# A change to a kernel

A Trainium2 kernel in raw Bass. Each change is traced through the code before it is run; then its result is given, and at the end why.

## The inputs

From the reference program:

~~~python
kernel_name = 'mk_adaln_d2_jaxref_r8_0a9a56'
~~~

The reference program's inputs, by name, type and shape:

~~~text
L0_attn_x: float32 [4, 512, 128]
L0_attn_Wqkv: float32 [384, 128]
L0_attn_Wout: float32 [128, 128]
L0_attn_bout: float32 [128]
L0_ffn_rms_w: float32 [128]
L0_ffn_gate_w: float32 [8, 128]
L0_ffn_W1: float32 [8, 128, 512]
L0_ffn_b1: float32 [8, 512]
L0_ffn_W2: float32 [8, 512, 128]
L0_ffn_b2: float32 [8, 128]
L0_c: float32 [4, 128]
L0_wmod: float32 [128, 768]
L1_attn_past_states: float32 [2, 1, 256, 128]
L1_attn_Wq: float32 [128, 128]
L1_attn_bq: float32 [128]
L1_attn_Wk: float32 [128, 128]
L1_attn_bk: float32 [128]
L1_attn_Wv: float32 [128, 128]
L1_attn_bv: float32 [128]
L1_attn_Wo: float32 [128, 128]
L1_attn_bo: float32 [128]
L1_attn_Wrq: float32 [128, 128]
L1_attn_brq: float32 [128]
L1_attn_Wrk: float32 [128, 128]
L1_attn_brk: float32 [128]
L1_attn_Wrv: float32 [128, 128]
L1_attn_brv: float32 [128]
L1_attn_Wg: float32 [256, 128]
L1_attn_bg: float32 [128]
L1_ffn_Wg: float32 [128, 8]
L1_ffn_W1: float32 [8, 128, 512]
L1_ffn_W3: float32 [8, 128, 512]
L1_ffn_W2: float32 [8, 512, 128]
L1_c: float32 [4, 128]
L1_wmod: float32 [128, 768]
~~~

## The kernel

This version passes the check below. Parts that the changes do not touch are left out, as marked.

~~~python
from contextlib import ExitStack
import concourse.bass as bass
from concourse import mybir
F32 = mybir.dt.float32
F32R = mybir.dt.float32r
BF16 = mybir.dt.bfloat16
I32 = mybir.dt.int32
U32 = mybir.dt.uint32
ALU = mybir.AluOpType
ACT = mybir.ActivationFunctionType
# ... lines 11 to 17 stand in the diff
BR = {"qkv": (0, 384), "o0": (384, 128), "o1": (512, 128), "rq": (640, 128), "rkv": (768, 256), "g": (1024, 128)}
# ... lines 19 to 26 stand in the diff
GROUP_OF = tuple(tuple(g for q in range(3) for g in range(len(GROUPS[l])) if q in GROUPS[l][g]) for l in range(2))
ROWS = tuple(tuple(sum(TILES_OF[q] for q in qs) for qs in GROUPS[l]) for l in range(2))
FULL = tuple((128 * 2 * sum(TILES_OF[:q + 1]) - 127 * E + 127) // 128 for q in range(2))
MOST = (128 * 2 * sum(TILES_OF) + 127 * E) // 128
OLD = (128 * 2 * sum(TILES_OF[:2]) + 127 * E) // 128 - FULL[1]
SLOTS = (tuple(n + E - 1 for n in ROWS[0]), (FULL[0], FULL[1] - FULL[0], MOST - FULL[1]))
OFF = (0, FULL[0], FULL[1])
PER, SPARE = 16, 24
# ... lines 35 to 40 left out
ROW = 132
ST_TAKES = ("mT",)
CLAMPED = "VectorE has bounded the numbers by the last expert or tile before it writes them"
LAG = 2
# ... lines 45 to 51 stand in the diff
ZERO_PARTS = [(0, g, j) for g in range(2) for j in range(0, SLOTS[0][g], 8)] + [(1, 0, E * PER + j) for j in range(0, SPARE, 8)]
L0_UNITS = [("L0", b, b, g) for b in range(NB) for g in range(4)]
L1_SEQ = [("self", 0), ("self", 1), ("rec", 0), ("self", 2), ("rec", 1), ("self", 3), ("rec", 2), ("rec", 3)]
L1_UNITS = [(kind, k, b, g) for k, (kind, b) in enumerate(L1_SEQ) for g in range(4)]
# ... lines 56 to 67 stand in the diff
def in_turn(*gens):
    for g in gens:
        yield from g
def slow(g):
    for _ in g:
# ... lines 73 to 91 left out
def xs_loads(l, c):
    return sum(chunk_tiles(1, k) if l else 1 for k in range(c % 4, c + 1, 4))
# ... lines 94 to 102 stand in the diff
    return next((m for m in range(n - 1, -1, -1) if weight_set(l, m) == weight_set(l, n)), None)
def v_at(g):
    return VG * g - 16 * (g % 2)
def plan():
    order, flags = [], set()
    def do(*phase):
        order.append(phase)
# ... lines 110 to 118 left out
    def prep_qkv(l, b, k):
        do("xh", l, b)
        yield from wait(2)
        do("hT", l, b)
        yield
# ... lines 124 to 130 stand in the diff
            for b in range(NB):
                do("scb", l, b)
# ... lines 133 to 147 left out
        for what in ("Va1", "Kbd2"):
# ... lines 149 to 158 left out
    def qprep(l, u, unit):
        do("ldq", l, u)
        yield
    def front(l, u, unit):
# ... lines 163 to 175 left out
        yield from wait(AFTER_MAX[l])
        do("mT", l, u)
        flags.add(("shifted", l, u))
# ... lines 179 to 185 stand in the diff
            if l == 0:
                for j in range(4):
# ... lines 188 to 212 left out
    def epi0(b):
        do("oT0", b)
        yield
        do("proj0", b)
        if b < 3:
            yield
# ... lines 219 to 234 stand in the diff
        do("gate", b)
        yield
        do("half", b)
# ... lines 238 to 245 left out
    def token_rows(l, b):
        gap = 1 if b == 3 else 2
        yield from ln_stats(f"rows{l}{b}", [b], gap)
        for part in ("rows", "rowsC", "rowsS"):
            do(part, l, b)
            if b < 3 or part == "rowsS":
                yield
        if l == 0:
            do("rms", b)
            yield
            do("rmsum", b)
            yield from wait(gap + 3 if b < 3 else gap)
            do("rmsrec", b)
        yield from wait(3)
        do("rowsT", l, b)
        yield from wait(2 if b < 3 else 1)
        do("logits", l, b)
        yield
    def route(l, q):
# ... lines 265 to 309 left out
        for ph in chain:
# ... lines 311 to 360 left out
        ns, tiles, chunks, where = SLOTS[l][0], TILES[l], CHUNKS[l], CHUNK_OF[l]
# ... lines 362 to 405 left out
    def leftovers():
        for q in (1, 2):
            for n in range(TILES_OF[q]):
                do("gather", 0, q, n)
                yield from wait(2)
        for b in (2, 3):
            yield from wait(6)
            yield from slow(combine(0, b))
        for t in range(4):
            yield
            do("clearRV", t)
            do("clearkst", t)
        do("past1")
    def prep_next():
        while ("sum", 0, 0) not in flags:
            yield
        yield from ln_stats("next", [0], 3)
        do("xh", 1, 0)
# ... lines 424 to 433 stand in the diff
    def past_prep():
        do("past0")
        yield
        do("pastT")
        yield
        for t in range(4):
            do("pastkv", t)
            yield
        do("past2")
    def past_keys():
        for g in range(4):
            do("pastK", g)
            yield from wait((6, 14, 4, 4)[g])
    def modulation(b):
        do("modsgn", 1, b)
        yield
# ... lines 450 to 455 stand in the diff
        hops = (wait(n) for n in HOPS)
        do("oTr", b, k)
        yield from next(hops)
# ... lines 459 to 505 left out
    def wiping():
        for k in range(E):
            do("wipe", k)
            yield from wait(16)
    def pipeline(l, units, prep, fast):
        starts = {}
# ... lines 512 to 518 stand in the diff
            starts.setdefault(step, []).append(slow(g))
        for step, g in fast:
            starts.setdefault(step, []).append(g)
        play(starts)
# ... lines 523 to 532 left out
    do("clear", "Kbd0")
    do("clear", "Kbd1")
# ... lines 535 to 548 stand in the diff
             + [(at["ln", b], ln_stats(f"b{b}", [b], 2)) for b in range(1, NB)] + [(6, constants())],
             [(0, clearing()), (at["route", 0], in_turn(token_rows(0, 0), token_rows(0, 1), route(0, 0))),
              (at["route", 1], in_turn(epi0(2), token_rows(0, 2), route(0, 1))), (at["first"], first_tokens(0)),
              (at["experts"], experts(0)),
# ... lines 553 to 569 stand in the diff
                                 (at["route", 1], in_turn(token_rows(1, 2), route(1, 1))),
# ... lines 571 to 579 stand in the diff
    return ph[0] in ST_TAKES
class Waits:
    def __init__(self, eng):
        self.eng, self.had = eng, {}
    def wait_ge(self, s, v):
        if v > self.had.get(s.name, 0):
            self.eng.wait_ge(s, v)
            self.had[s.name] = v
def program(nc, d):
    with ExitStack() as ctx:
        base = (nc.sbuf_base + 63) // 64 * 64
        top = [base]
        def sem(name):
            return ctx.enter_context(nc.semaphore(name))
        def at(name, shape, dt, off):
            return nc.alloc_sbuf_tensor_at(name, shape, dt, offset=off)
# ... lines 596 to 608 left out
        ident = sb("ident", [128, 128])
# ... lines 610 to 617 stand in the diff
        back8, marks16 = iotas[:, 0:E], iotas[:, 8:24]
        rowno = iotas[:, 64:88]
        mask_off = top[0]
# ... lines 621 to 625 left out
        wo = [sb("wo0", [128, 128])]
        wqkv1_off = top[0]
        wqkv.append(sb("wqkv1", [128, 384]))
        wo.append(sb("wo1", [128, 128]))
# ... lines 630 to 634 left out
        wrq = sb("wrq", [128, 128])
        wrkv = sb("wrkv", [128, 256])
        wg = sb("wg", [128, 2, 128])
# ... lines 638 to 652 left out
        RKT = at("RKT", [128, 4, 512], F32R, fw0)
        QK0 = top[0]
# ... lines 655 to 666 stand in the diff
        Et = [sb(f"Et{i}", [128, 2, 512]) for i in range(4)]
        rv0 = top[0]
# ... lines 669 to 673 left out
        hT = sb("hT", [128, 512])
# ... lines 675 to 682 left out
        oT = sb("oT", [128, 512])
        outs0 = top[0]
        outs = [sb(f"outs{i}", [128, 512]) for i in range(2)]
        kst = at("kst", [128, 4, 512], F32, outs0)
        outT0 = top[0]
        outT = [sb(f"outT{i}", [128, 512]) for i in range(2)]
# ... lines 689 to 704 left out
        ffns = []
# ... lines 706 to 804 left out
        Xd1 = nc.dram_tensor("Xd1", ((E * PER + SPARE) * 128, ROW), F32, kind="Internal").ap()
        Yd = [nc.dram_tensor(f"Yd0{g}", (SLOTS[0][g] * 128, D), F32, kind="Internal").ap() for g in range(2)]
        Dq = [nc.dram_tensor(f"Dq{i}", (H, 32, 512), F32, kind="Internal").ap() for i in range(2)]
        Dk = [nc.dram_tensor(f"Dk{i}", (H, 32, 512), F32, kind="Internal").ap() for i in range(2)]
# ... lines 809 to 813 left out
        units = [L0_UNITS, L1_UNITS]
        def number(*names):
            return {ph: n for n, ph in enumerate(ph for ph in order if ph[0] in names)}
        def before(ph, *names):
            return sum(p[0] in names for p in order[:spot_of[ph]])
# ... lines 819 to 835 left out
        n_split = number("split")
        n_ksplit = {ph: n for n, ph in enumerate(p for p in order if p[0] == "split" and (p[1] == 0 or L1_SEQ[p[3]][0] == "self"))}
# ... lines 838 to 840 left out
        L1_KEYS = [u for u, unit in enumerate(L1_UNITS) if unit[0] != "rec"]
        def earlier(ph, names, same):
            return next((p for p in order[:spot_of[ph]][::-1] if p[0] in names and same(p)), None)
# ... lines 844 to 856 stand in the diff
            return k_staged, 48 * (n_ksplit["split", l, (k, L1_SEQ[k][1])[l], k] + 1)
        def has_keys(l, k):
            return l == 0 or L1_SEQ[k][0] == "self"
# ... lines 860 to 871 stand in the diff
        def filled(ph):
            return n_misc[ph] + 1
        def taken(ph):
            return (dve_took, n_dve[ph] + 1) if by_vector(ph) else (act_took, n_act[ph] + 1)
# ... lines 876 to 887 stand in the diff
        q_high, k_high, q_low, k_low = sem("q_high"), sem("k_high"), sem("q_low"), sem("k_low")
        xs_in = [[sem(f"xs_in{l}{i}") for i in range(4)] for l in range(2)]
        y_stored = [[sem(f"y_stored{l}{i}") for i in range(4)] for l in range(2)]
        scattered = [[sem(f"scattered{l}{g}") for g in range(len(SLOTS[l]))] for l in range(2)]
        gathered = [[sem(f"gathered{l}{b}") for b in range(NB)] for l in range(2)]
        out_stored = sem("out_stored")
        misc_full, act_took, dve_took = sem("misc_full"), sem("act_took"), sem("dve_took")
        mx_full, mx_red = sem("mx_full"), sem("mx_red")
        st_full, exp_done = sem("st_full"), sem("exp_done")
        pv_half, pvs_done = sem("pv_half"), sem("pvs_done")
        hid1_full, hid3_full, y_full = sem("hid1_full"), sem("hid3_full"), sem("y_full")
        silu_done, h_done, y_out = sem("silu_done"), sem("h_done"), sem("y_out")
# ... lines 900 to 903 left out
        norm_done, res_done, comb_done = sem("norm_done"), sem("res_done"), sem("comb_done")
# ... lines 905 to 908 left out
        dve_step, pool_step = sem("dve_step"), sem("pool_step")
        rows_set, squares_done = sem("rows_set"), sem("squares_done")
        z_mc, z_v, z_kbd, z_ones, z_zero = sem("z_mc"), sem("z_v"), sem("z_kbd"), sem("z_ones"), sem("z_zero")
# ... lines 912 to 948 left out
        L0_TILES = len(TILES[0])
# ... lines 950 to 954 left out
        def _(e):
            sp = Waits(e)
            def load(key, out, src):
                e.dma_start(out, src).then_inc(ld[key], 16)
            for ph in order:
                what, a = ph[0], ph[1:]
                if what == "begin":
                    load("x0", x[:, 0:4, :], d["x"][0].rearrange("(t p) n -> p t n", p=128))
                    load("id", ident[:, :], d["ident"])
                    load("brow", brf[:, :], d["brow"])
                    load("cols2", cols2[:, :], d["cols2"])
                    for i in range(2):
# ... lines 967 to 995 stand in the diff
                    n = q_no(l, u)
                    sp.wait_ge(ld[f"rows{k % 2}"], 32)
                    sp.wait_ge(*q_stored(l, k))
                    if n >= NQ:
                        l_, u_ = (0, n - NQ) if n - NQ < 16 else (1, n - NQ - 16)
                        sp.wait_ge(st_full, n_st["st", l_, u_, 3, 3] + 1)
                    if l and 0 < u < NQ:
                        sp.wait_ge(y_full, before(("between",), "output"))
                        sp.wait_ge(comb_done, before(("between",), "combine"))
# ... lines 1005 to 1008 left out
                elif what == "ldk":
                    l, u = a
                    kind, k, b, g = units[l][u]
                    slot = n_ksplit["split", l, b, k] % 2
                    sp.wait_ge(ld[f"rows{slot}"], 32)
                    sp.wait_ge(*k_stored(l, k))
                    if l == 0:
                        if u >= 3:
                            sp.wait_ge(st_full, n_st["st", 0, u - 3, 3, 3] + 1)
                        else:
                            sp.wait_ge(z_kbd, u + 1)
                        for j in range(4):
                            e.dma_start(Kbd[u % 3][32 * j:32 * j + 32, j, :].bitcast(F32), Dk[slot][4 * g + j, :, :]
# ... lines 1022 to 1037 stand in the diff
                    e.dma_start(xh[:, :].rearrange("p (s n) -> p s n", s=4),
                                d["past"].rearrange("q o (c p) n -> p (q o c) n", p=128)).then_inc(ld["past"], 16)
                elif what == "loadx":
# ... lines 1041 to 1043 left out
                    for part in range(g + 1) if l else (g,):
                        sp.wait_ge(scattered[l][part], 16 * ROWS[l][part] * (l + 1))
                    if c % 4 >= 2 or c % 4 and l == 0:
                        sp.wait_ge(pv_half, FFN_PV[l])
# ... lines 1048 to 1056 left out
                    _, ids = nc.values_load_multi_w_load_instructions(
                        ffns[1].ids[0:1, OFF[g] + j:OFF[g] + j + m], engines=[mybir.EngineType.SP], min_val=0,
                        max_val=E * PER + SPARE - 1)
                    for t in range(m):
                        rows = Xd1.rearrange("(s p) n -> p s n", p=128)[:, bass.ds(ids[t], 1), :]
# ... lines 1062 to 1082 left out
            def settle(ins):
                nonlocal steps
                ins.then_inc(pool_step, 1)
                steps += 1
                pool.wait_ge(pool_step, steps)
# ... lines 1088 to 1257 left out
        def _(e):
# ... lines 1259 to 1264 left out
            def load(key, out, src):
                e.dma_start(out, src).then_inc(ld[key], 16)
            def evict(ph, out, func=ACT.Copy, **kw):
                act.wait_ge(misc_full, filled(ph))
                e.activation(out, bank(ph)[:, :], func, **kw).then_inc(act_took, 1)
            for ph in order:
                what, a = ph[0], ph[1:]
# ... lines 1272 to 1277 stand in the diff
                    act.wait_ge(ld["wqkv0"], 16)
                    load("mask", maskw[:, :], d["mask"])
                    load("wm0r", wmod[0][:, 256:768], d["wmod0"][:, 256:768])
# ... lines 1281 to 1296 left out
                elif what == "zeros":
# ... lines 1298 to 1300 left out
                    wide = (D, ROW)[l]
                    e.dma_start((Xd1 if l else Xd0[g]).rearrange("(s p) n -> p s n", p=128)[:, j:j + m, :],
                                zero[:, 0:wide].unsqueeze(1).broadcast_to([128, m, wide])).then_inc(zeroed[l], 16)
                elif what == "wipe":
                    k, = a
                    blank, rows = 128 * E * PER, 128 * PER
# ... lines 1307 to 1321 left out
                elif what == "w1":
                    act.wait_ge(pv_half, 2 * before(ph, "pv"))
                    act.wait_ge(misc_full, before(ph, *MISC))
                    act.wait_ge(comb_done, before(ph, "combine"))
# ... lines 1326 to 1336 stand in the diff
                    if n:
                        act.wait_ge(q_staged, 48 * n)
                    if l == 0:
                        evict(ph, Xq[:, :])
                    else:
                        act.wait_ge(ld["bcol"], 16)
# ... lines 1343 to 1367 left out
                elif what == "mT":
                    l, u = a
                    rows = 64 if units[l][u][0] == "rec" else 32
# ... lines 1371 to 1376 left out
                elif what == "st":
                    l, u, c, j = a
                    s = n_st[ph]
                    q0 = 128 * c if l == 0 else 0
# ... lines 1381 to 1383 left out
                    e.activation(Et[s // 2 % 4][:, j % 2, q0:512], bank(ph)[:, q0:512], ACT.Exp,
                                 scale=SCALE).then_inc(exp_done, 1)
# ... lines 1386 to 1399 left out
                elif what == "outs":
                    b, = a
                    if b >= 2:
                        act.wait_ge(blend_done, n_blend["blend", b - 2, L1_SEQ.index(("rec", b - 2))] + 1)
                    else:
                        act.wait_ge(misc_full, filled(("pastK", 3)))
                    evict(ph, outs[b % 2][:, :])
                elif what == "outT":
# ... lines 1408 to 1414 stand in the diff
                    l, b = a
                    gone = oT_let_go(ph)
                    if gone is not None:
                        act.wait_ge(gone[0], gone[1])
                    if l == 0:
                        act.wait_ge(ld["rms"], 16)
# ... lines 1421 to 1508 left out
        def _(e):
# ... lines 1510 to 1518 left out
            def turn(src, n=4):
                for t in range(n):
                    ins = nc.tensor.transpose(bank(ph)[:, t * 128:(t + 1) * 128], src(t), ident[:, :])
                ins.then_inc(misc_full, 1)
# ... lines 1523 to 1538 left out
            for ph in order:
# ... lines 1540 to 1546 left out
                if what == "modcol":
                    l, = a
                    pe.wait_ge(sc_done, 1)
                    pe.wait_ge(ld[f"wm{l}"], 16)
                    for i in range(2):
                        ins = nc.tensor.matmul(bank(ph)[:, 4 * i:4 * i + 4], wmod[l][:, i * 128:(i + 1) * 128],
                                               sc[:, 4 * l:4 * l + 4], start=True, stop=True)
# ... lines 1554 to 1559 stand in the diff
                    l, b = a
                    pe.wait_ge(scb_done, n_scb["scb", l, b] + 1)
                    pe.wait_ge(ld[("wm0r", "wm1")[l]], 16)
                    nc.tensor.matmul(bank(ph)[:, :], scb[:, 4 * l + b, :], wmod[l][:, 256:768],
                                     start=True, stop=True).then_inc(misc_full, 1)
                elif what == "hT":
                    l, b = a
# ... lines 1567 to 1572 stand in the diff
                    pe.wait_ge(ld[f"wqkv{l}"], 16)
                    n0 = 0 if what == "pq" else 128
                    nc.tensor.matmul(bank(ph)[:, :], wqkv[l][:, n0:n0 + 128], hT[:, :], start=True, stop=True).then_inc(misc_full, 1)
# ... lines 1576 to 1587 left out
                elif what == "mT":
                    l, u = a
                    pe.wait_ge(mcol_done, n_mcol["mcol", l, u] + 1)
                    nc.tensor.transpose(bank(ph)[:, 0:128], Mc[l][u % 2][:, :], ident[:, :]).then_inc(misc_full, 1)
                elif what == "mx":
                    l, u, t, j = a
                    kind, k, b, g = units[l][u]
                    n = 128 * (t + 1) if l == 0 else 512
                    r = slice(32 * j, 32 * j + 32) if l else slice(0, 128)
                    pe.wait_ge(*q_ready(l, u))
                    if kind == "rec":
# ... lines 1599 to 1605 stand in the diff
                elif what == "st":
                    l, u, c, j = a
# ... lines 1608 to 1614 stand in the diff
                elif what in ("pva", "pv"):
                    l, u, c = a
                    kind, k, b, g = units[l][u]
                    rec = kind == "rec"
                    cols = slice(128 * c, 512) if l == 0 else slice(0, 256) if what == "pva" else slice(256, 512)
                    first, done = c == 0 and (rec or g % 2 == 0), c == 3 and (rec or g % 2 == 1)
                    if first:
                        pe.wait_ge(pvs_done, before(ph, "fin"))
# ... lines 1623 to 1651 left out
                elif what == "proj0":
                    pe.wait_ge(*taken(("oT0", a[0])))
                    pe.wait_ge(ld["wo0"], 16)
                    project([oT], [wo[0][:, :]], "o0")
                elif what == "outs":
                    b, = a
                    pe.wait_ge(*taken(("oT1", b, L1_SEQ.index(("self", b)))))
                    pe.wait_ge(ld["wo1"], 16)
# ... lines 1660 to 1667 stand in the diff
                    pe.wait_ge(ld["wrq"], 16)
                    nc.tensor.matmul(bank(ph)[:, :], wrq[:, :], outT[b % 2][:, :], start=True, stop=True).then_inc(misc_full, 1)
                elif what == "gate":
                    b, = a
                    pe.wait_ge(*taken(("oTr", b, L1_SEQ.index(("rec", b)))))
                    pe.wait_ge(ld["wg"], 16)
# ... lines 1674 to 1769 left out
        def _(e):
# ... lines 1771 to 1773 left out
            def step(ins):
                nonlocal steps
                ins.then_inc(dve_step, 1)
                steps += 1
            def settle():
                dve.wait_ge(dve_step, steps)
# ... lines 1780 to 1787 left out
            def high(dst, src):
                return e.tensor_scalar(dst.bitcast(I32), src.bitcast(I32), HI, None, ALU.bitwise_and)
# ... lines 1790 to 1796 left out
            for ph in order:
# ... lines 1798 to 1872 left out
                elif what == "hT" and by_vector(ph):
                    l, b = a
                    hT_free(ph)
                    dve.wait_ge(modcol_done, l + 1)
# ... lines 1877 to 1882 stand in the diff
                    dve.wait_ge(*taken(("pq", l, b, k) if has_keys(l, k) else ("rq", b, k)))
                    if n:
                        dve.wait_ge(q_staged, 48 * n)
                        high(hq[:, :], Xq[:, :]).then_inc(q_high, 1)
                    else:
                        high(hq[:, :], Xq[:, :]).then_inc(q_high, 1)
                        dve.wait_ge(q_high, 1)
                        e.tensor_tensor(Xq[:, :], Xq[:, :], hq[:, :], ALU.subtract).then_inc(q_low, 1)
# ... lines 1891 to 1900 left out
                elif what == "mx":
                    l, u, t, j = a
                    kind, k, b, g = units[l][u]
# ... lines 1904 to 2074 left out
                        e.tensor_tensor(r["both"][:, :, :], r["hot0"][:, :, :], r["hot1"][:, :, :], ALU.add).then_inc(hot_done, 1)
# ... lines 2076 to 2087 left out
                    e.tensor_copy(r["rank"][:, :, :], bank(ph)[:, 0:8 * nt].rearrange("p (n e) -> p n e", e=E)).then_inc(dve_took, 1)
# ... lines 2089 to 2100 left out
                    step(e.tensor_tensor(r["rank"][:, :, :], r["rank"][:, :, :], r["carry"][:, :, 0:nt].rearrange("p e n -> p n e"), ALU.add))
# ... lines 2102 to 2399 left out
def kernel(**inputs):
# ... lines 2401 to 2409 left out
    arrays = {
# ... lines 2411 to 2417 left out
        "iotas": np.tile(np.concatenate([8 - np.arange(8), 128 * np.arange(16), np.arange(40), 128 * np.arange(24) + 1]).astype(np.float32), (128, 1))
        + (np.arange(88)[None, :] >= 64).astype(np.float32) * q[:, None].astype(np.float32),
# ... lines 2420 to 2426 stand in the diff
        "b2": np.tile(a["L0_ffn_b2"].reshape(1, -1), (128, 1)),
        "wqkv0": a["L0_attn_Wqkv"].T,
# ... lines 2429 to 2439 left out
        "gatew1": a["L1_ffn_Wg"],
        "L1W1": a["L1_ffn_W1"],
# ... lines 2442 to 2447 stand in the diff
        host["in_" + name] = np.ascontiguousarray(v)
        aps[name] = nc.dram_tensor("in_" + name, v.shape, mybir.dt.from_np(v.dtype), kind="ExternalInput").ap()
# ... lines 2450 to 2453 left out
~~~

## The check

Each version is built for the chip and then run in the instruction-level simulator with its race detector on. The run must end, and the outputs must be finite and agree with the reference within bounds. A version can fail by a data race, a semaphore race, a deadlock, NaN or inf, wrong values, a read of memory that it has not written, or a refusal by the build. The simulator fills memory that was never written with NaN and refuses most reads of bytes that still belong to an earlier tile.

## Change 1, to the kernel above

~~~diff
--- before.py
+++ after.py
@@ -11,7 +11,7 @@
 AX = mybir.AxisListType
 NB, NT, D, H, DH = 4, 16, 128, 16, 8
 F, E = 512, 8
-NQ = 4
+NQ, NK = 4, 4
 SCALE = DH ** -0.5
 HI = -4096
 VG, VW = 144, 576
@@ -19,8 +19,8 @@
 NBR = 1152
 NW, LEAD = 5, 3
 NRING, NST = 4, 3
-KPREP, QPREP, FRONT, BACK = (3, 4), 0, (10, 12), (34, 36)
-AFTER_MAX, FINISH = (2, 3), (2, 5)
+KPREP, QPREP, FRONT, BACK = (3, 1), (0, 2), (10, 12), (35, 40)
+AFTER_MAX, FINISH = (2, 2), (2, 3)
 PARTS = ((0, 1), (2,), (3,))
 TILES_OF = tuple(4 * len(bs) for bs in PARTS)
 GROUPS = (((0,), (1, 2)), ((0,), (1,), (2,)))
@@ -45,7 +45,7 @@
 HOPS = (1, 1, 0, 2, 0, 0, 1, 3, 0, 0, 1, 1, 1, 0)
 SENDS = (1, 1, 1)
 LAST_USE = (15, 27)
-WARM = (8, 6, 3, 24)
+WARM = (8, 6, 3, 12, 14)
 EARLY = tuple(range(1, NW))
 AHEAD = ()
 NA, NF = len(AHEAD), 4
@@ -56,12 +56,12 @@
 TILES = [[(g, j) for g in range(len(SLOTS[l])) for j in range(SLOTS[l][g])] for l in range(2)]
 CHUNKS = [[(g, j) for g in range(len(SLOTS[l])) for j in range(0, SLOTS[l][g], 4)] for l in range(2)]
 CHUNK_OF = [{(g, j): (CHUNKS[l].index((g, j // 4 * 4)), j % 4) for g, j in TILES[l]} for l in range(2)]
-STEPS0 = {("qkv", 1): 40, ("qkv", 2): 104, ("qkv", 3): 168, ("epi", 0): 106, ("epi", 1): 170, ("ln", 1): 16, ("ln", 2): 72,
+STEPS0 = {("qkv", 1): 34, ("qkv", 2): 98, ("qkv", 3): 162, ("epi", 0): 106, ("epi", 1): 170, ("ln", 1): 16, ("ln", 2): 72,
           ("ln", 3): 136, ("route", 0): 186, ("route", 1): 234, ("route", 2): 296, "first": 240, "experts": 295, "next": 296}
-STEPS1 = {("self", 1): 41, ("rec", 0): 111, ("self", 2): 169, ("rec", 1): 239, ("self", 3): 297, ("rec", 2): 367, ("rec", 3): 431,
+STEPS1 = {("self", 1): 35, ("rec", 0): 112, ("self", 2): 163, ("rec", 1): 239, ("self", 3): 291, ("rec", 2): 367, ("rec", 3): 434,
           ("blend", 0): 263, ("blend", 1): 391, ("blend", 2): 503, ("rows", 0): 331, ("route", 0): 406, ("route", 1): 522,
-          ("route", 2): 556, "weights": 424, "past": 59, ("ln", 1): 22, ("ln", 2): 148, ("ln", 3): 276, ("mod", 0): 100,
-          ("mod", 1): 124, ("mod", 2): 148, ("mod", 3): 172, "wipe": 60, "keys": 92, "first": 480, "experts": 550}
+          ("route", 2): 560, "weights": 430, "weights2": 250, "past": 59, ("ln", 1): 22, ("ln", 2): 148, ("ln", 3): 276, ("mod", 0): 100,
+          ("mod", 1): 124, ("mod", 2): 148, ("mod", 3): 172, "wipe": 60, "keys": 84, "first": 480, "experts": 554}
 def wait(n):
     for _ in range(n):
         yield
@@ -94,9 +94,7 @@
 def ones_ahead(ph):
     if ph[0] != "mx" or ph[1] == 0:
         return 0
-    if ph[2] < 2:
-        return 2 if ph[4] % 2 == 0 else 0
-    return 0
+    return (3, 1)[ph[2]] if ph[2] < 2 and ph[4] % 2 == 0 else 0
 def weight_set(l, n):
     return n % NW if l == 0 or n < NF else (0, 1, 4, 2, 3)[(n - NF) % NW]
 def had_set(l, n):
@@ -124,7 +122,11 @@
         for what in ("pq", "pk", "vp", "split"):
             do(what, l, b, k)
             yield
-        do("stage", l, b, k)
+        yield from stage(l, b, k)
+    def stage(l, b, k):
+        for piece in range(6 if l == 0 or L1_SEQ[k][0] == "self" else 3):
+            do("stage", l, b, k, piece)
+            yield
     def constants():
         yield from wait(6)
         for l in range(2):
@@ -179,7 +181,7 @@
         yield
         do("mput", l, u)
     def normal(l, u):
-        yield from wait(FINISH[l] if (l, u) != (1, 31) else 0)
+        yield from wait(FINISH[l] if (l, u) not in ((0, 15), (1, 31)) else 0)
         do("norm", l, u)
     def back(l, u, unit, starts, at):
         for c in range(4):
@@ -219,16 +221,17 @@
         do("add0", b)
     def epi_self(b, k, k2):
         do("oT1", b, k)
+        yield from wait(3)
+        do("outT", b)
+        yield from wait(3)
+        do("rq", b, k2)
         yield from wait(2)
+        do("split", 1, b, k2)
+        yield from wait(2)
+        for _ in stage(1, b, k2):
+            yield from wait(2)
         do("outs", b)
-        yield from wait(2)
-        do("outT", b)
-        yield from wait(2)
-        do("rq", b, k2)
         yield
-        do("split", 1, b, k2)
-        yield
-        do("stage", 1, b, k2)
     def epi_rec(b, k):
         do("oTr", b, k)
         yield
@@ -424,10 +427,12 @@
         yield from wait(2)
         do("hT", 1, 0)
         yield
-        for what in ("pq", "pk", "vp", "split"):
+        for what in ("pq", "pk", "split"):
             do(what, 1, 0, 0)
             yield
-        do("stage", 1, 0, 0)
+        do("vp", 1, 0, 0)
+        for _ in stage(1, 0, 0):
+            pass
         yield
         do("ldq", 1, 0)
         do("ldk", 1, 0)
@@ -450,6 +455,9 @@
         do("modabs", 1, b)
     def layer1_weights():
         do("w1")
+        yield
+    def layer1_weights2():
+        do("w1b")
         yield
     def last_batch():
         b, k, q, tag = 3, 7, 2, "rows13"
@@ -512,7 +520,7 @@
         for u, unit in enumerate(units):
             if u:
                 starts.setdefault(16 * u + KPREP[l], []).append(kprep(l, u, unit))
-                starts.setdefault(16 * u + QPREP, []).append(qprep(l, u, unit))
+                starts.setdefault(16 * u + QPREP[l], []).append(qprep(l, u, unit))
             starts.setdefault(16 * u + FRONT[l], []).append(front(l, u, unit))
             starts.setdefault(16 * u + BACK[l], []).append(back(l, u, unit, starts, 16 * u + BACK[l]))
         for step, g in prep:
@@ -535,14 +543,17 @@
     do("hT", 0, 0)
     do("warm", 2)
     do("brow", 1)
-    for what in ("pq", "pk", "vp", "split"):
+    do("k0")
+    do("q0")
+    for what in ("pq", "pk", "vp"):
         do(what, 0, 0, 0)
     do("warm", 3)
-    do("stage", 0, 0, 0)
+    do("k0put")
+    do("split", 0, 0, 0)
+    for _ in stage(0, 0, 0):
+        pass
     do("brow", 2)
     do("brow", 3)
-    do("ldq", 0, 0)
-    do("ldk", 0, 0)
     at = STEPS0
     pipeline(0, L0_UNITS, [(at["qkv", b], prep_qkv(0, b, b)) for b in range(1, NB)]
              + [(at["epi", b], epi0(b)) for b in range(2)]
@@ -553,17 +564,18 @@
               (at["route", 2], in_turn(epi0(3), token_rows(0, 3), route(0, 2))),
               (at["next"], prep_next())])
     do("between")
+    do("warm", 4)
     where = {s: k for k, s in enumerate(L1_SEQ)}
-    at, prep = STEPS1, []
+    at, prep, fast = STEPS1, [], []
     for k, (kind, b) in enumerate(L1_SEQ):
         if k:
-            prep.append((at[kind, b], epi_self(b, where["self", b], k) if kind == "rec" else prep_qkv(1, b, k)))
+            (fast if kind == "rec" else prep).append((at[kind, b], epi_self(b, where["self", b], k) if kind == "rec" else prep_qkv(1, b, k)))
         if kind == "rec" and b < 2:
             prep.append((at["blend", b], epi_rec(b, k)))
-    prep += [(at["rows", 0], token_rows(1, 0)), (at["weights"], layer1_weights()), (at["past"], past_prep())]
+    prep += [(at["rows", 0], token_rows(1, 0)), (at["weights"], layer1_weights()), (at["weights2"], layer1_weights2()), (at["past"], past_prep())]
     prep += [(at["ln", b], ln_stats(f"late{b}", [b], 3)) for b in range(1, NB)]
     prep += [(at["mod", b], modulation(b)) for b in range(NB)]
-    pipeline(1, L1_UNITS, prep, [(4, leftovers()), (at["wipe"], wiping()), (at["keys"], past_keys()),
+    pipeline(1, L1_UNITS, prep, fast + [(4, leftovers()), (at["wipe"], wiping()), (at["keys"], past_keys()),
                                  (at["route", 0], in_turn(slow(token_rows(1, 1)), route(1, 0))),
                                  (at["first"], first_tokens(1)), *((k, ahead(n)) for n, k in enumerate(AHEAD)),
                                  (at["blend", 2], slow(epi_rec(2, 6))),
@@ -571,9 +583,9 @@
                                  (at["experts"], experts(1)), (at["route", 2], last_batch())])
     do("end")
     return order
-MISC = {"modcol", "modrow", "hT", "pq", "pk", "vp", "mT", "norm", "oT0", "proj0", "oT1", "outs", "outT", "rq", "oTr",
+MISC = {"modcol", "modrow", "hT", "k0", "q0", "pq", "pk", "vp", "mT", "norm", "oT0", "proj0", "oT1", "outs", "outT", "rq", "oTr",
         "gate", "rowsT", "logits", "rank", "getx", "pastT", "pastkv", "pastK"}
-VECTOR_TAKES = {"modcol", "norm", "proj0", "logits", "rank", "pastkv"}
+VECTOR_TAKES = {"modcol", "k0", "q0", "norm", "proj0", "logits", "rank", "pastkv"}
 def by_vector(ph):
     return ph[0] in VECTOR_TAKES or ph == ("hT", 0, 0)
 def beside_st(ph):
@@ -610,8 +622,8 @@
         tri = sb("tri", [128, 128])
         joined = {n: at(f"joined{n}", [128, E, n + 1], F32, top[0] + 32 * 5 * (n // 8)) for n in (4, 8)}
         top[0] += 512
-        rmsh = at("rmsh", [128, 5], F32, top[0] + 32)
-        rmsw, half, bcol = rmsh[:, 0:1], rmsh[:, 1:2], rmsh[:, 2:5]
+        rmsh = at("rmsh", [128, 6], F32, top[0] + 32)
+        rmsw, half, bcol = rmsh[:, 0:1], rmsh[:, 1:2], rmsh[:, 2:6]
         cols2 = sb("cols2", [2, 2])
         onesM = sb("onesM", [128, 128])
         iotas = sb("iotas", [128, 88])
@@ -655,12 +667,15 @@
         qk1 = QK0 + 16640
         va0 = top[0] = qk1 + 16640
         Xq, hq, Xk, hk = (at(name, [128, 512], F32, QK0 + 2048 * i) for i, name in enumerate(("Xq", "hq", "Xk", "hk")))
+        u0 = at("u0", [128, 264], F32, QK0 + 10240)
+        U0k, U0q, T0 = (at(name, [128, 512], F32, qk1 + 2048 * i) for i, name in enumerate(("U0k", "U0q", "T0")))
+        K0 = at("K0", [128, 512], F32R, qk1 + 6144)
         Mc = [[at(f"Mc{l}{i}", [128, 128], F32, (QK0 + 8192, qk1)[l] + 512 * i) for i in range(2)] for l in range(2)]
         Ms = [[at(f"Ms{l}{i}", [64, 128], F32, (QK0 + 8192, qk1)[l] + 1024 + 512 * i) for i in range(2)] for l in range(2)]
         Va = [sb(f"Va{i}", [128, 4, VW]) for i in range(2)]
         kbd0 = top[0]
         Kbd = [sb(f"Kbd{i}", [128, 4, 512], F32R) for i in range(3)]
-        KT = [at(f"KT{i}", [128, 512], F32R, kbd0 + 2048 * i) for i in range(3)]
+        KT = [at(f"KT{i}", [128, 512], F32R, kbd0 + 2048 * i) for i in range(NK)]
         modB = [[sb(f"modB0{b}", [128, 512]) for b in range(NB)], modB1]
         qa0 = top[0]
         Qs = [sb(f"Qs{i}", [128, 512], F32R) for i in range(NQ)]
@@ -844,13 +859,15 @@
         def q_no(l, u):
             return 16 * l + u
         def q_ready(l, u):
-            return q_in[q_no(l, u) % NQ], 16 * (q_no(l, u) // NQ + 1)
+            n = q_no(l, u)
+            return (q_in[n % NQ], 16 * (n // NQ + (n % NQ > 0))) if n else taken(("q0",))
         def m_ready(l, u):
-            return m_in[u % 2], 64 * (q_no(l, u) // 2 + 1)
+            return m_in[u % 2], sum(64 if units[k][v][0] == "rec" else 32 for k in range(l + 1)
+                                    for v in range(u % 2, u + 1 if k == l else 16, 2))
         def k_ready(l, u):
             if l == 0:
-                return kbd_in[u % 3], 64 * (u // 3 + 1)
-            return kt_in[u % 3], 16 * sum(v <= u and v % 3 == u % 3 for v in L1_KEYS)
+                return (kbd_in[u % 3], 64 * (u // 3 + (u % 3 > 0))) if u else (k0_put, 4)
+            return kt_in[u % NK], 16 * sum(v <= u and v % NK == u % NK for v in L1_KEYS)
         def q_stored(l, k):
             return q_staged, 48 * (n_split["split", l, (k, L1_SEQ[k][1])[l], k] + 1)
         def k_stored(l, k):
@@ -860,12 +877,12 @@
         def mc_cols(l, u, M_):
             kind = units[l][u][0]
             if kind == "rec":
-                both = M_[:, 0:64].rearrange("p (j past two t) -> p t j past two", j=4, past=2, two=2)
+                both = M_[:, 0:64].rearrange("p (past two j t) -> p t j past two", j=4, past=2, two=2)
                 return both[:, :, :, :, 0], both[:, :, :, :, 1]
-            both = M_[:, 0:32].rearrange("p (j two t) -> p t j two", j=4, two=2)
+            both = M_[:, 0:32].rearrange("p (two j t) -> p t j two", j=4, two=2)
             return both[:, :, :, 0], both[:, :, :, 1]
         def keys_let_go(u):
-            had = [v for v in L1_KEYS if v < u and v % 3 == u % 3]
+            had = [v for v in L1_KEYS if v < u and v % NK == u % NK]
             return st_full, n_st[("st", 1, had[-1], 3, 3) if had else ("st", 0, 15, 3, 3)] + 1
         def last_max(l, u):
             return n_mx["mx", l, u, 3, (3, 1)[l]] + 1
@@ -876,12 +893,13 @@
         def bank(ph):
             return st[n_bank[ph] % NST] if ph in n_bank else ring[n_ring[ph] % NRING]
         names = ("c", "wm0", "wm0r", "wm1", "x0", "x1", "x2", "x3", "id", "mask", "wqkv0", "wo0", "brow", "cols2", "tri", "iotas",
-                 "rows0", "rows1", "bcol", "gw0", "rms", "wqkv1", "wo1", "wrq", "wrkv", "gw1", "wg", "w1", "w2", "b2", "l1w1", "l1w3", "l1w2",
+                 "rows0", "rows1", "bcol", "u0", "gw0", "rms", "wqkv1", "wo1", "wrq", "wrkv", "gw1", "wg", "w1", "w2", "b2", "l1w1", "l1w3", "l1w2",
                  "past")
         ld = {k: sem("ld_" + k) for k in names}
         zeroed, wiped = [sem(f"zeroed{l}") for l in range(2)], sem("wiped")
         kbd_in = [sem(f"kbd_in{i}") for i in range(3)]
-        kt_in = [sem(f"kt_in{i}") for i in range(3)]
+        kt_in = [sem(f"kt_in{i}") for i in range(NK)]
+        u0_in, k0_put = sem("u0_in"), sem("k0_put")
         q_in = [sem(f"q_in{i}") for i in range(NQ)]
         m_in = [sem(f"m_in{i}") for i in range(2)]
         q_staged, k_staged = sem("q_staged"), sem("k_staged")
@@ -967,29 +985,26 @@
                         for n, rows in enumerate((Dq, Dk)):
                             load(f"rows{i}", rows[i][:, 24:32, :], d["rows8"][n])
                 elif what == "stage":
-                    l, b, k = a
-                    n, slot = n_split["split", l, b, k], k % 2
-                    if n >= 2:
-                        for i in range(NQ):
-                            sp.wait_ge(q_in[i], 16 * (n - 1))
-                    sp.wait_ge(q_high, n + 1)
-                    for piece in (0, 2):
-                        e.dma_start(Dq[slot][:, 8 * piece:8 * piece + 8, :], hq[:, :]).then_inc(q_staged, 16)
-                    sp.wait_ge(q_low, n + 1)
-                    e.dma_start(Dq[slot][:, 8:16, :], Xq[:, :]).then_inc(q_staged, 16)
-                    if has_keys(l, k):
-                        n = n_ksplit["split", l, b, k]
-                        slot = n % 2
-                        if n >= 2:
-                            m = n - 2
-                            l_, k_ = next(p[1::2] for p in n_ksplit if n_ksplit[p] == m)
-                            for g in range(4):
-                                sp.wait_ge(*k_ready(l_, 4 * k_ + g))
+                    l, b, k, piece = a
+                    sp_ = ("split", l, b, k)
+                    of = n_split if piece < 3 else n_ksplit
+                    n = of[sp_]
+                    if n >= 2 and piece % 3 == 0:
+                        had = next(p for p in of if of[p] == n - 2)
+                        for g in range(4):
+                            sp.wait_ge(*(q_ready if piece < 3 else k_ready)(had[1], 4 * had[3] + g))
+                    if piece in (0, 1):
+                        sp.wait_ge(q_high, n + 1)
+                        e.dma_start(Dq[k % 2][:, 16 * piece:16 * piece + 8, :], hq[:, :]).then_inc(q_staged, 16)
+                    elif piece == 2:
+                        sp.wait_ge(q_low, n + 1)
+                        e.dma_start(Dq[k % 2][:, 8:16, :], Xq[:, :]).then_inc(q_staged, 16)
+                    elif piece in (3, 4):
                         sp.wait_ge(k_high, n + 1)
-                        for piece in (0, 1):
-                            e.dma_start(Dk[slot][:, 8 * piece:8 * piece + 8, :], hk[:, :]).then_inc(k_staged, 16)
+                        e.dma_start(Dk[n % 2][:, 8 * piece - 24:8 * piece - 16, :], hk[:, :]).then_inc(k_staged, 16)
+                    else:
                         sp.wait_ge(k_low, n + 1)
-                        e.dma_start(Dk[slot][:, 16:24, :], Xk[:, :]).then_inc(k_staged, 16)
+                        e.dma_start(Dk[n % 2][:, 16:24, :], Xk[:, :]).then_inc(k_staged, 16)
                 elif what == "ldq":
                     l, u = a
                     kind, k, b, g = units[l][u]
@@ -1022,16 +1037,15 @@
                                         ).then_inc(kbd_in[u % 3], 16)
                     else:
                         sp.wait_ge(*keys_let_go(u))
-                        e.dma_start(KT[u % 3][:, :].bitcast(F32), Dk[slot][4 * g:4 * g + 4, :, :].rearrange("j r n -> (j r) n")
-                                    ).then_inc(kt_in[u % 3], 16)
+                        e.dma_start(KT[u % NK][:, :].bitcast(F32), Dk[slot][4 * g:4 * g + 4, :, :].rearrange("j r n -> (j r) n")
+                                    ).then_inc(kt_in[u % NK], 16)
                 elif what == "mput":
                     l, u = a
                     wide = 4 if units[l][u][0] == "rec" else 2
                     q = Qs[q_no(l, u) % NQ]
                     sp.wait_ge(*taken(("mT", l, u)))
-                    for j in range(4):
-                        e.dma_start(q[32 * j + 24:32 * j + 24 + wide, :].bitcast(F32),
-                                    Ms[l][u % 2][4 * wide * j:4 * wide * j + 4 * wide, :]).then_inc(m_in[u % 2], 16)
+                    for m in range(wide):
+                        e.dma_start(q[24 + m:128:32, :].bitcast(F32), Ms[l][u % 2][16 * m:16 * m + 16, :]).then_inc(m_in[u % 2], 16)
                 elif what == "past0":
                     p = earlier(ph, ("hT",), lambda p: True)
                     sp.wait_ge(misc_full, filled(p))
@@ -1272,6 +1286,7 @@
                 if what == "begin":
                     e.dma_start(cT[:, :], d["cT"]).then_inc(ld["c"], 16)
                     e.dma_start(wmod[0][:, 0:256], d["wmod0"][:, 0:256]).then_inc(ld["wm0"], 16)
+                    load("u0", u0[:, :], d["u0"])
                     e.dma_start(wqkv[0][:, :], d["wqkv0"]).then_inc(ld["wqkv0"], 16)
                     act.wait_ge(ld["c"], 16)
                     e.activation(sc[:, :], cT[:, :], ACT.Silu).then_inc(sc_done, 1)
@@ -1326,11 +1341,27 @@
                     B = ffns[1]
                     load("l1w1", B.W1[:, :, :], d["L1W1"].rearrange("e p f -> p e f"))
                     load("l1w3", B.W3[:, :, :], d["L1W3"].rearrange("e p f -> p e f"))
+                elif what == "w1b":
+                    act.wait_ge(misc_full, before(ph, *MISC))
+                    act.wait_ge(comb_done, before(ph, "combine"))
+                    B = ffns[1]
                     load("l1w2", B.W2[:, :, :, :].rearrange("p e c n -> p (e c) n"),
                          d["L1W2"].rearrange("e (c p) n -> p (e c) n", p=128))
                 elif what == "modrow":
                     l, b = a
                     evict(ph, modB[l][b][:, :])
+                elif what == "k0":
+                    act.wait_ge(misc_full, filled(ph))
+                    e.activation(U0k[:, :], bank(ph)[:, :], ACT.Identity, scale=u0[:, 259:260], bias=u0[:, 260:261]).then_inc(u0_in, 1)
+                elif what == "q0":
+                    act.wait_ge(misc_full, filled(ph))
+                    e.activation(U0q[:, :], bank(ph)[:, :], ACT.Copy, scale=u0[:, 257:258]).then_inc(u0_in, 1)
+                elif what == "k0put":
+                    act.wait_ge(z_kbd, 1)
+                    act.wait_ge(*taken(("k0",)))
+                    for j in range(2):
+                        s = slice(32 * j, 32 * j + 32)
+                        e.activation(Kbd[0][s, j, :], K0[s, :], ACT.Copy).then_inc(k0_put, 1)
                 elif what in ("pq", "rq"):
                     l, b, k = a if what == "pq" else (1, *a)
                     n = n_split["split", l, b, k]
@@ -1408,7 +1439,10 @@
                     b, = a
                     if b >= 2:
                         act.wait_ge(misc_full, filled(("gate", b - 2)))
-                    evict(ph, outT[b % 2][:, :])
+                    else:
+                        act.wait_ge(misc_full, filled(("pastK", 3)))
+                    act.wait_ge(ld["bcol"], 16)
+                    evict(ph, outT[b % 2][:, :], ACT.Identity, bias=bcol[:, 3:4])
                 elif what == "gate":
                     evict(ph, oT[:, :], ACT.Tanh, scale=0.5)
                 elif what == "rowsT":
@@ -1554,6 +1588,8 @@
                     ins.then_inc(misc_full, 1)
                 elif what == "warm":
                     pe.wait_ge(z_ones, 1)
+                    if a[0] == 4:
+                        pe.wait_ge(h_done, L0_TILES)
                     for _ in range(WARM[a[0]]):
                         nc.tensor.matmul(pv[:, 0:128], onesM[:, :], onesM[:, :], start=True, stop=True)
                 elif what == "modrow":
@@ -1567,6 +1603,11 @@
                     pe.wait_ge(ld["id"], 16)
                     pe.wait_ge(xh_done, n_xh["xh", l, b] + 1)
                     turn(lambda t: xh[:, t * 128:(t + 1) * 128])
+                elif what in ("k0", "q0"):
+                    pe.wait_ge(*taken(("hT", 0, 0)))
+                    pe.wait_ge(ld["u0"], 16)
+                    n0 = 128 if what == "k0" else 0
+                    nc.tensor.matmul(bank(ph)[:, :], u0[:, n0:n0 + 128], hT[:, :], start=True, stop=True).then_inc(misc_full, 1)
                 elif what in ("pq", "pk"):
                     l, b, k = a
                     pe.wait_ge(*taken(("hT", l, b)))
@@ -1599,7 +1640,7 @@
                         keys = RKT[r, g, :]
                         pe.wait_ge(*taken(("pastK", g)))
                     else:
-                        keys = KT[u % 3][r, :] if l else Kbd[u % 3][r, j, :]
+                        keys = KT[u % NK][r, :] if l else Kbd[u % 3][r, j, :]
                         pe.wait_ge(*k_ready(l, u))
                     nc.tensor.matmul(bank(ph)[:, 0:n], Qs[q_no(l, u) % NQ][r, t * 128:(t + 1) * 128], keys[:, 0:n],
                                      start=True, stop=True).then_inc(mx_full, 1)
@@ -1608,7 +1649,7 @@
                     kind, k, b, g = units[l][u]
                     q0 = 128 * c if l == 0 else 0
                     r = slice(32 * j, 32 * j + 32) if l else slice(0, 128)
-                    keys = RKT[r, g, :] if kind == "rec" else KT[u % 3][r, :] if l else Kbd[u % 3][:, j, :]
+                    keys = RKT[r, g, :] if kind == "rec" else KT[u % NK][r, :] if l else Kbd[u % 3][:, j, :]
                     pe.wait_ge(*m_ready(l, u))
                     nc.tensor.matmul(bank(ph)[:, q0:512], keys[:, c * 128:(c + 1) * 128], Qs[q_no(l, u) % NQ][r, q0:512],
                                      start=True, stop=True).then_inc(st_full, 1)
@@ -1660,8 +1701,9 @@
                     project([oT], [wo[1][:, :]], "o1")
                 elif what == "outT":
                     b, = a
-                    pe.wait_ge(*taken(("outs", b)))
-                    turn(lambda t: outs[b % 2][:, t * 128:(t + 1) * 128])
+                    pe.wait_ge(*taken(("oT1", b, L1_SEQ.index(("self", b)))))
+                    pe.wait_ge(ld["wo1"], 16)
+                    nc.tensor.matmul(bank(ph)[:, :], wo[1][:, :], oT[:, :], start=True, stop=True).then_inc(misc_full, 1)
                 elif what == "rq":
                     b, k2 = a
                     pe.wait_ge(*taken(("outT", b)))
@@ -1877,6 +1919,23 @@
                     dve.wait_ge(misc_full, filled(ph))
                     e.tensor_scalar(hT[:, :], bank(ph)[:, :], modT[l][:, 1, b:b + 1], modT[l][:, 0, b:b + 1],
                                     ALU.mult, ALU.add).then_inc(dve_took, 1)
+                elif what in ("k0", "q0"):
+                    dve.wait_ge(misc_full, filled(ph))
+                    settle()
+                    step(high(T0[:, :], bank(ph)[:, :]))
+                    settle()
+                    dve.wait_ge(u0_in, 1 if what == "k0" else 2)
+                    if what == "k0":
+                        e.scalar_tensor_tensor(K0[:, :], T0[:, :], u0[:, 258:259], U0k[:, :], ALU.mult, ALU.add).then_inc(dve_took, 1)
+                        dve.wait_ge(*taken(ph))
+                    else:
+                        e.scalar_tensor_tensor(Qs[0][:, :], T0[:, :], u0[:, 256:257], U0q[:, :], ALU.mult, ALU.add).then_inc(dve_took, 1)
+                        dve.wait_ge(*taken(ph))
+                elif what == "k0put":
+                    dve.wait_ge(z_kbd, 1)
+                    for j in range(2, 4):
+                        s = slice(32 * j, 32 * j + 32)
+                        e.tensor_copy(Kbd[0][s, j, :], K0[s, :]).then_inc(k0_put, 1)
                 elif what == "split":
                     l, b, k = a
                     n = n_split[ph]
@@ -2420,7 +2479,7 @@
         "cols2": np.eye(2, dtype=np.float32),
         "rows8": np.stack([np.zeros((16, 8, 512), np.float32),
                            np.tile(np.where(np.arange(8) < 2, -1.0, 0.0).astype(np.float32)[None, :, None], (16, 1, 512))]),
-        "bcol": np.stack([a["L1_attn_bq"], a["L1_attn_bk"], a["L1_attn_brq"]], axis=1),
+        "bcol": np.stack([a["L1_attn_bq"], a["L1_attn_bk"], a["L1_attn_brq"], a["L1_attn_bo"]], axis=1),
         "brow": np.tile(np.concatenate([a["L1_attn_bq"], a["L1_attn_bk"], a["L1_attn_bv"], a["L0_attn_bout"],
                                         a["L1_attn_bo"], a["L1_attn_brq"], a["L1_attn_brk"], a["L1_attn_brv"],
                                         a["L1_attn_bg"]]), (2, 1)),
@@ -2442,6 +2501,14 @@
         "L1W3": a["L1_ffn_W3"],
         "L1W2": a["L1_ffn_W2"],
     }
+    rows = np.arange(128) % 32
+    kind = np.where(rows < 24, rows // 8, 3)
+    wide = 8 * (np.arange(128) // 32) + rows % 8
+    def signs(low):
+        return [np.where(kind == 3, 0.0, np.where(kind == low, -1.0, 1.0)), (kind == low).astype(np.float64)]
+    wt = a["L0_attn_Wqkv"].T
+    arrays["u0"] = np.concatenate([wt[:, wide], wt[:, 128 + wide]] + [c.astype(np.float32)[:, None] for c in (
+        *signs(1), *signs(2), np.where((rows == 24) | (rows == 25), -1.0, 0.0), *[np.zeros(128)] * 3)], axis=1)
     nc = bacc.Bacc("TRN2", target_bir_lowering=False, num_devices=1)
     host, aps = {}, {}
     for name, v in arrays.items():
~~~

### Trace

1. Inventory, in diff order.
- NK=4; KPREP, QPREP (now per layer), FRONT, BACK, AFTER_MAX, FINISH, WARM[4] and STEPS0/1: plan order only; ones_ahead: counts of ones matmuls before an mx.
- stage becomes single pieces (6, or 3 for "rec"): Dq, Dk, q_staged, k_staged.
- epi_self order becomes oT1, outT, rq, split, stage, outs.
- prep_next moves vp after split.
- w1b is separated from w1 (W2, ld l1w2).
- The prologue gains k0, q0 and k0put; ldq(0,0) and ldk(0,0) go.
- warm 4 writes pv.
- rmsh widens to 6 columns; bcol gains bo.
- New u0, U0k, U0q, T0, K0; KT has 4 slots; semaphores u0_in, k0_put, ld_u0, kt_in3.
- q_ready, m_ready, k_ready, keys_let_go, the Mc column order and mput change.
- outT becomes a direct matmul with a bias.
- The host builds u0.

2. Are the u0 columns right? Two 128-wide weight blocks, then `*signs(1), *signs(2)`, the -1 column and three zeros give 264. Column 256 is the q sign, 257 the q-low selector, 258 and 259 the same for k, 260 the -1 rows. For q, kind 1 gives raw - high, kinds 0 and 2 give high, kind 3 gives 0. The staged layout agrees: high at rows 0:8 and 16:24, low at 8:16, zeros in 24:32. For k, kind 2 gives raw - high, and rows 24 and 25 give 0 + bias -1, matching rows8. `wide` selects head j of group 0. The values agree.

3. Who orders k0? PE waits `taken(("hT",0,0))` and `ld["u0"]`, then increments misc_full. ACT and DVE both wait `filled(ph)`, so the u0 load precedes their scalar reads through PE. DVE writes T0, settles, waits u0_in 1, writes K0, and waits `taken(ph)`. The q0 write of T0 therefore follows the K0 read. u0_in is raised only by ACT, in order, so values 1 and 2 are unambiguous. dve_took rises only after u0_in, so a reuse of the bank behind `taken` also follows ACT's read.

4. Do ACT and DVE collide on that bank? ACT reads `bank(ph)[:, :]` for U0k while DVE reads it in `high(T0...)`; both wait on the same misc_full value and nothing orders them. The Trainium skill's PSUM page says that two engines reading one bank and quadrant together raise PSUM_COLLISION on hardware, reads against reads included. Neither writes, so no value depends on their order as memory accesses. Whether this simulator reports a read pair as a bank conflict is not shown. This stays open as a risk.

5. k0put: ACT copies blocks j=0,1 after z_kbd and `taken(("k0",))`; DVE copies j=2,3 after its own completed K0 wait and z_kbd. Each adds one per block, 4 in all, and `k_ready(0,0)` waits `k0_put, 4`. Source and output partitions are equal, and starts 0, 32, 64, 96 are quadrant starts. Everything PE reads of Kbd[0] is thus zeroed or copied first.

6. Do the counts survive the removed unit-0 loads? q_in: n=1 gives 16, n=4 gives 16·(1+0)=16 (first load in slot 0), n=5 gives 32. kbd_in: u=1 gives 64, u=3 gives 64, its first DMA set. Both agree with the increments. The removed ldq/ldk waits on rows0 recur in every later ldq/ldk, which wait `ld[f"rows..."]` themselves.

7. mput: a non-rec unit issues 2 DMAs, 32 counts, a rec unit 4, 64 counts; m_ready sums exactly these. `q[24+m:128:32]` names 4 partitions of 512, against 16 Ms rows of 128. The new order `(past two j t)` puts row 16m+4j+t at Qs row 32j+24+m, segment t. This is the old mapping with the DMA cut another way. Other m_in waits stand in omitted lines.

8. Stage pieces: 3 and 4 write Dk rows 0:8 and 8:16, 5 writes 16:24, so 48 counts per split remain. Reuse of Dq at n=2 waits q_ready of units 0..3; unit 0 gives q0's dve_took, units 1..3 their loads. For k, unit 0 gives k0_put. The n=11 stage (rec 3) waits for layer-1 units 20..23, whose ldq entries are planned by step 16·23+2=370, ahead of 434. Those loads are earlier on SP, so no cycle appears.

9. Do loads follow their stores? rec 0: oT1 at 112, outT 115, rq 118, split 120, pieces 122, 124, 126; ldq of unit 8 at 130. rec 3: 434, last piece 448, ldq of unit 28 at 450. rec 1 ends its pieces at 253 against 258. All precede.

10. outT: wo1 as stationary and oT as moving give wo1ᵀ·oT, the transpose of the old projection, and bo becomes a per-partition bias. kst covers outs and outT (8192 bytes). The old protection came through outs; the new ACT line `act.wait_ge(misc_full, filled(("pastK", 3)))` restores it for b<2. pastK 3 is planned at 84+6+14+4=108, before 115. For b≥2 the gate(b-2) wait remains.

11. oT stays readable until outs: rec 1 reaches outs at 255 and blend 0 starts at 263; rec 2 383 against 391. The body of oT_let_go is omitted, but outs remains the later oT reader.

12. KT[3] sits at kbd0+6144, inside Kbd[0] (8192 bytes). First use waits `st(0,15,3,3)`, after all layer-0 key reads; later uses wait the unit four back. Closed.

13. Space and operands: u0 occupies QK0+10240..11296, past Ms[0], which ends at 10240. U0k..K0 take 8192 bytes from qk1, inside its 16640; Mc[1] there is a layer-1 buffer. Other aliases lie in omitted lines. rmsh reaches 32+24=56 bytes.

14. warm 4 waits h_done for all layer-0 tiles before writing pv; whether FFN outputs share pv is omitted. w1b drops the pv_half wait; the address of W2 is omitted. The shorter ln-to-xh gaps depend on the omitted ln_stats.

15. Weighing: counts, layouts and the restored kst wait hold. The riskiest new access is the pair of unordered reads of the k0/q0 bank; its reuse is closed by DVE's u0_in wait before dve_took. Next come the unseen aliases of qk1 and W2. A pass is forecast, with a race or bank conflict as the main alternative.

Verdict before the run: it passes the check (chance of passing: 66 in 100).

### Result

The version failed with a data race.

~~~text
PsumBankConflict: PSUM bank conflict (core 0): DVE READ(ring2) and the earlier Activation READ(ring2) both use PSUM bank 3, partitions 0-31, and nothing orders them: the earlier instruction is Activation instruction #17 and engine DVE is only synchronized with Activation instructions through #5.
Prior Instruction I-2519 : ACT Activation wait:S[misc_full]>=3 out=[dt.float32@U0k_94_set:[[512, 128], [1, 512]]] in=[dt.float32@ring2_set:[[512, 128], [1, 512]], dt.float32@u0_93_set+260:[[264, 128], [1, 1]], dt.float32@u0_93_set+259:[[264, 128], [1, 1]], 0] func=ActivationFunctionType.Identity  update:S[u0_in]++1
Current Instruction I-11978 : DVE TensorScalarPtr wait:S[dve_step]>=3 out=[dt.int32@T0_96_set:[[512, 128], [1, 512]]] in=[dt.int32@ring2_set:[[512, 128], [1, 512]], -4096] op0=AluOpType.bitwise_and reverse0=False op1=AluOpType.bypass reverse1=False apply_transpose=False is_tensor_scalar_addr=False is_scalar_tensor_tensor=False is_tensor_tensor_scan=False negate_second_output=False  update:S[dve_step]++1
~~~

## Trying a fix

Step 4 found this: ACT #17, the `U0k` activation, and DVE's `T0` read share ring2, bank 3, with nothing ordering them. The `u0_in` wait follows the DVE read; moving it ahead orders both `k0` and `q0` reads.

~~~diff
--- before.py
+++ after.py
@@ -1923,7 +1923,7 @@
                     dve.wait_ge(misc_full, filled(ph))
                     settle()
+                    dve.wait_ge(u0_in, 1 if what == "k0" else 2)
                     step(high(T0[:, :], bank(ph)[:, :]))
                     settle()
-                    dve.wait_ge(u0_in, 1 if what == "k0" else 2)
                     if what == "k0":
                         e.scalar_tensor_tensor(K0[:, :], T0[:, :], u0[:, 258:259], U0k[:, :], ALU.mult, ALU.add).then_inc(dve_took, 1)
~~~

ACT raises `u0_in` when its bank read completes, so 1 and 2 now precede the matching DVE reads of `k0` and `q0`. ACT's activations wait only for `misc_full`, and its wait on `taken(("k0",))` comes later, so no cycle appears. No count or address changes. The remaining risk is a fault that the early stop hid: an alias in omitted lines, `warm` 4 writing `pv`, or the earlier W2 load. Chance of passing: 77 in 100.

The patched version passed the check.

The run confirms that the moved `u0_in` wait orders the `k0` and `q0` reads and that no further fault stops the check; the patched version was not run on a chip. The patch cures the fault and gives up only the overlap of the two bank reads, which was the fault. The forecast's aliases in omitted lines were guesses, and the pass reported none.

## Why change 1 failed

The deciding rule is that two engines may not access one PSUM bank and quadrant at once, reads against reads included; it comes from the message and the Trainium skill's PSUM page. Before the change `k0` and `q0` did not exist, and `taken` names one engine, VectorE or ScalarE, for each phase's bank. By that page overlapping reads raise `PSUM_COLLISION`, status 1004, and mostly return wrong data, so a chip is exposed whenever they overlap.

The trace in hindsight. Step 4 found the exact pair and then misjudged it. It cited "reads against reads included" and still wrote "Neither writes, so no value depends on their order as memory accesses". The same PSUM page says that colliding readers mostly get wrong data, so the values do depend on overlap. It then left open whether the simulator reports a read pair; the check's list does not name bank conflicts, but the result shows that it does report one, as a data race.

Step 3 is right that reuse of the bank follows ACT's read, but it covers only later users, not DVE's own read. Step 15 named the pair of reads the riskiest new access, closed only the reuse of the bank, and still ranked a certain missing edge below a pass. The "main alternative" it named was the actual result.

Step 12's "the unit four back" holds only for layer-1 units 4 to 7; for units 12 to 15 and 20 to 23 `keys_let_go` names the unit eight back, the slot's last key unit, so the step's conclusion stands. Step 1's "plan order only" does not fit `WARM`, whose entries are counts of warm-up matmuls, and the step leaves out `WARM[3]`, cut from 24 to 12; neither bears on the fault.

To carry over. When a change lets ScalarE and VectorE both evacuate one PSUM bank after the same matmul, look for a wait that orders the two reads themselves; a wait placed later for the SBUF result does not order them, and two reads that overlap in one bank and quadrant already collide.
